# Two layers of token-routed GELU adapters with residual and layer normalization

A Trainium2 kernel in raw Bass, and a series of changes to it. Each change is traced through the code, then its result is given.

The kernel sorts 128 blocks by routed adapter, pads them into 65 pairs, and runs every pair through layer 0 and then layer 1, which makes 130 pairs in the pipeline. SP loads rows and weights and stores rows. TensorE multiplies operands split into a high and a low part, with seven block products for the up projection. ScalarE makes the high parts, seeds PSUM with the biases, applies GELU and squares; VectorE makes the low parts, transposes and adds the products onto the rows; Pool forms block sums and handles the up bias, gamma and beta. Each engine runs its own software pipeline over the pairs, and weights are reloaded only where `c_new` marks a new adapter. Counting semaphores, with thresholds computed from the pair or phase number, order all accesses across engines.

## The inputs

The reference program's inputs, by name, type and shape:

~~~text
x: float32 [128, 128, 1024]
itok_B_1_2: int32 [128]
L0_cond_W_down: float32 [3, 1024, 512]
L0_cond_b_down: float32 [3, 512]
L0_cond_W_up: float32 [3, 512, 1024]
L0_cond_b_up: float32 [3, 1024]
L0_cond_gamma: float32 [3, 1024]
L0_cond_beta: float32 [3, 1024]
L1_cond_W_down: float32 [3, 1024, 512]
L1_cond_b_down: float32 [3, 512]
L1_cond_W_up: float32 [3, 512, 1024]
L1_cond_b_up: float32 [3, 1024]
L1_cond_ln_w: float32 [3, 1024]
L1_cond_ln_b: float32 [3, 1024]
~~~

## The kernel

This version passes the check below.

~~~python
import concourse.bass as bass
import numpy as np
from concourse import mybir
from contextlib import ExitStack
NB = 128
H = 1024
K = 512
NP = NB // 2 + 1
NSLOT = 2 * NP
NPH = 2 * NP
XB = 6
M = 6
EPS = 1e-5
class Pair:
    def __init__(self, c, j=None):
        self.c, self.j = c, j
    def __add__(self, d):
        return Pair(self.c + d, self.j)
    def exists(self):
        return self.j is not None or 0 <= self.c < NPH
    def first(self):
        return self.j is None and self.c == 0
    def layer(self):
        return int(self.c >= NP)
    def times(self, per, plus=0):
        n = per * self.c + plus
        return n if self.j is None else self.j * (per * M) + n
    def slot(self, e):
        return 2 * (self.c % (XB // 2)) + e
    def lap(self, n):
        k = self.c // n + 1
        return k if self.j is None else self.j * (M // n) + k
def routed_adapters(nc, x, xB, itok, Wd, bd, Wu, bu, ga, be, out):
    fp32 = mybir.dt.float32
    fp32r = mybir.dt.float32r
    i32 = mybir.dt.int32
    ALU = mybir.AluOpType
    ACT = mybir.ActivationFunctionType
    ctx = ExitStack()
    with ctx:
        def sb(name, shape, dt=fp32):
            return ctx.enter_context(nc.sbuf_tensor(name, shape, dt))
        def pb(name, shape):
            return ctx.enter_context(nc.psum_tensor(name, shape, fp32))
        def sem(name):
            return ctx.enter_context(nc.semaphore(name))
        wdh = sb("wdh", [128, 8, K], fp32r)
        wdl = sb("wdl", [128, 8, K], fp32r)
        wuh = sb("wuh", [128, 7, 2, K], fp32r)
        wul = sb("wul", [128, 7, 2, K], fp32r)
        rwd = sb("rwd", [128, 2, 2, K])
        rwu = sb("rwu", [128, 2, 2, 2, K])
        cbd = sb("cbd", [128, K])
        cbu = sb("cbu", [128, H])
        cgb = sb("cgb", [128, 2, H])
        xt = sb("xt", [128, XB, H])
        xq = sb("xq", [128, 2, 4, 256])
        xh = sb("xh", [128, 2, H], fp32r)
        xl = sb("xl", [128, 2, H], fp32r)
        hg = sb("hg", [128, 2, K])
        hq = sb("hq", [128, 2, 4, 128])
        hT = sb("hT", [128, 2, K])
        cs = sb("cs", [128, 4, 256])
        hh = sb("hh", [128, 7, 256], fp32r)
        hl = sb("hl", [128, 7, 256], fp32r)
        ys = sb("ys", [128, 2, 4])
        nmean = sb("nmean", [128, 4])
        ssq = sb("ssq", [128, 2, 2, 2])
        var = sb("var", [128, 4])
        rstd = sb("rstd", [128, 4])
        mhalf = sb("mhalf", [128, 1])
        rooth = sb("rooth", [128, 1])
        jf = sb("jf", [128, 1])
        ct = sb("ct", [128, 8])
        ci = sb("ci", [128, 2], i32)
        c_ord = sb("c_ord", [1, NSLOT], i32)
        c_q = sb("c_q", [1, NPH], i32)
        c_new = sb("c_new", [1, NPH], i32)
        rf, tf, kf = (xt[:, 0, (NB + 1) * n:(NB + 1) * (n + 1)] for n in range(3))
        less, z0, z1 = (xt[:, 1, NB * n:NB * (n + 1)] for n in range(3))
        m0, m1, oneh = (xt[:, 2, NSLOT * n:NSLOT * (n + 1)] for n in range(3))
        pD = [pb("pD0", [128, K]), pb("pD1", [128, K])]
        bX = [pb("bX0", [128, K]), pb("bX1", [128, K])]
        bZ = pb("bZ", [128, K])
        xT = pb("xT", [128, H])
        pC = pb("pC", [128, K])
        junk = pC
        zero = xt[:, 3, :]
        it = xt[:, 4, 0:NB + 1].bitcast(i32)
        io = xt[:, 5, 0:NSLOT + 1].bitcast(i32)
        htok = nc.dram_tensor("htok", [2, 128, K], fp32).ap()
        mid = nc.dram_tensor("mid", [NSLOT, 128, H], fp32).ap()
        s_it, s_io, s_id, s_p, s_oh, s_pc, s_ctl = (sem(n) for n in (
            "s_it", "s_io", "s_id", "s_p", "s_oh", "s_pc", "s_ctl"))
        s_rd = [sem(f"s_rd{k}") for k in range(2)]
        s_ru = sem("s_ru")
        f_rd = sem("f_rd")
        f_ru = sem("f_ru")
        s_bd = sem("s_bd")
        s_bu = sem("s_bu")
        s_gb = sem("s_gb")
        s_cb = sem("s_cb")
        s_cg = sem("s_cg")
        s_seen = sem("s_seen")
        s_alone = sem("s_alone")
        s_zero = sem("s_zero")
        s_bits = sem("s_bits")
        s_wdh = sem("s_wdh")
        s_wdl = sem("s_wdl")
        s_wd = [sem(f"s_wd{k}") for k in range(2)]
        s_wuh = sem("s_wuh")
        s_wul = sem("s_wul")
        s_wu = [sem(f"s_wu{k}") for k in range(3)]
        s_sub = sem("s_sub")
        s_xq = [sem(f"s_xq{k}") for k in range(2)]
        s_x = [sem(f"s_x{k}") for k in range(XB)]
        s_st = [sem(f"s_st{k}") for k in range(XB)]
        s_T = sem("s_T")
        s_xh = sem("s_xh")
        s_xl = sem("s_xl")
        s_sd = sem("s_sd")
        s_Da = sem("s_Da")
        s_Db = sem("s_Db")
        s_hg = sem("s_hg")
        s_hs = [sem(f"s_hs{k}") for k in range(2)]
        s_hq = [sem(f"s_hq{k}") for k in range(2)]
        s_H = sem("s_H")
        s_S = sem("s_S")
        s_hh = sem("s_hh")
        s_hl = sem("s_hl")
        s_sx = sem("s_sx")
        s_sz = sem("s_sz")
        s_P = sem("s_P")
        s_v = sem("s_v")
        s_nm = sem("s_nm")
        s_sq = sem("s_sq")
        s_var = sem("s_var")
        s_rs = sem("s_rs")
        s_n = sem("s_n")
        s_z = sem("s_z")
        s_o = sem("s_o")
        def count(eng, s, p, per, plus):
            if p.exists():
                eng.wait_ge(s, p.times(per, plus))
        def steps(eng, body, low, high):
            for c in range(low, M):
                body(Pair(c))
            turns = (NP - 2 - M) // M
            with eng.Fori(0, turns) as j:
                for m in range(M):
                    body(Pair(M + m, j))
            mid_low, mid_high = M + M * turns, NP + 5
            for c in range(mid_low, mid_high):
                body(Pair(c))
            turns = (NPH - 2 - mid_high) // M
            with eng.Fori(0, turns) as j:
                for m in range(M):
                    body(Pair(mid_high + m, j))
            for c in range(mid_high + M * turns, high):
                body(Pair(c))
        def plain_steps(eng, body, low, high):
            for c in range(low, M):
                body(Pair(c))
            turns = (NPH - M) // M
            with eng.Fori(0, turns) as j:
                for m in range(M):
                    body(Pair(M + m, j))
            for c in range(M + M * turns, high):
                body(Pair(c))
        def blocks_landed(eng, p, e):
            if p.layer() == 0:
                eng.wait_ge(s_xq[e], p.times(16, 16))
            else:
                eng.wait_ge(s_xq[e], p.times(64, 64 - 48 * NP))
        def turned(eng, p, e):
            eng.wait_ge(s_T, p.times(2, e + 1 - 2 * NP))
        def new_phase(eng, p):
            return eng.value_load(c_new[0:1, bass.ds(p.times(1), 1)], min_val=0, max_val=1)
        def when_new(eng, p, do):
            if p.first():
                do(p)
            elif p.exists():
                with eng.If(new_phase(eng, p) == 1):
                    do(p)
        class Phases:
            def __init__(self, eng, name):
                self.eng = eng
                self.reg = eng.alloc_register(name)
                eng.reg_mov(self.reg, 0)
            def next(self):
                before = self.eng.snap(self.reg)
                self.eng.reg_add(self.reg, self.reg, 1)
                return before
        b11, b12, b21, b22 = (rwu[:, g, :, n, :] for g in range(2) for n in range(2))
        block = ctx.enter_context(nc.Block())
        @block.sync
        def _(eng):
            eng.dma_start(it[:, 0:NB], itok.rearrange("(a n) -> a n", a=1).broadcast_to([128, NB])).then_inc(s_it, 16)
            eng.dma_start(it[:, NB:NB + 1], itok.rearrange("(n a) -> n a", a=1)).then_inc(s_it, 16)
            eng.wait_ge(s_ctl, 1)
            pd1 = Phases(eng, "sp_pd1")
            pd2 = Phases(eng, "sp_pd2")
            pu = Phases(eng, "sp_pu")
            def adapter(p):
                return bass.ds(eng.value_load(c_q[0:1, bass.ds(p.times(1), 1)], min_val=0, max_val=5), 1)
            def item(p, e):
                s = p.times(2, e - 2 * NP * p.layer())
                return eng.value_load(c_ord[0:1, bass.ds(s, 1)], min_val=0, max_val=NB - 1)
            def quarter(row, c, q):
                eng.wait_ge(f_rd, c * 4 + (q + 1))
                for a in range(4):
                    r = 256 * a + 64 * q
                    eng.dma_start(rwd[32 * a:32 * a + 32, q % 2, :, :],
                                  Wd[row, r:r + 64, :].rearrange("a (k i) n -> (a i) k n", i=32))\
                       .then_inc(s_rd[q % 2], 16)
            def first_weights(p):
                row, c = adapter(p), pd1.next()
                quarter(row, c, 0)
                quarter(row, c, 1)
                count(eng, s_sd, p + -1, 2, 2)
                eng.dma_start(cbd[:, :], bd[row, :].broadcast_to([128, K])).then_inc(s_bd, 16)
            def down_rest(p):
                row, c = adapter(p), pd2.next()
                quarter(row, c, 2)
                quarter(row, c, 3)
            def up_weights(p):
                row, c = adapter(p), pu.next()
                eng.wait_ge(f_ru, c + 1)
                for g in range(2):
                    for a in range(4):
                        r = 128 * a + 64 * g
                        eng.dma_start(rwu[32 * a:32 * a + 32, g, :, :, :].rearrange("p c n k -> p c (n k)"),
                                      Wu[row, r:r + 64, :].rearrange("a (k i) n -> (a i) k n", i=32)).then_inc(s_ru, 16)
            def load_blocks(p, e):
                if not p.exists():
                    return
                if p.layer() == 0:
                    o = item(p, e)
                    count(eng, s_xl, p + -1, 2, e + 1)
                    eng.dma_start(xq[:, e, :, :].rearrange("p b n -> p (b n)"),
                                  xB[bass.ds(o, 1), :, :].rearrange("a p n -> (a p) n")).then_inc(s_xq[e], 16)
                else:
                    o = p.times(2, e - 2 * NP)
                    if (p + -1).layer() == 0:
                        count(eng, s_xl, p + -1, 2, e + 1)
                    else:
                        turned(eng, p + -1, e)
                    for a in range(4):
                        eng.dma_start(xq[32 * a:32 * a + 32, e, :, :],
                                      mid[bass.ds(o, 1), :, 256 * a:256 * a + 256]
                                      .rearrange("a (b j) n -> (a j) b n", j=32)).then_inc(s_xq[e], 16)
            def load_rows(p, e):
                if p.exists():
                    k = p.slot(e)
                    o = item(p, e) if p.layer() == 0 else p.times(2, e - 2 * NP)
                    if (p + -3).exists():
                        eng.wait_ge(s_st[k], (p + -3).lap(3) * 16)
                    eng.dma_start(xt[:, k, :], (x if p.layer() == 0 else mid)[bass.ds(o, 1), :, :]
                                  .rearrange("a p n -> (a p) n")).then_inc(s_x[k], 16)
            def store(p, e):
                if p.exists():
                    k = p.slot(e)
                    o = p.times(2, e) if p.layer() == 0 else item(p, e)
                    if p.layer() == 1 and e == 1:
                        eng.wait_ge(s_st[p.slot(0)], p.lap(3) * 16)
                        eng.sem_inc(s_alone, 1)
                    if p.layer() == 1 and e == 0 and p.j is None and p.c == NPH - 1:
                        eng.wait_ge(s_st[(p + -1).slot(1)], (p + -1).lap(3) * 16)
                    count(eng, s_o, p, 2, e + 1)
                    eng.dma_start((mid if p.layer() == 0 else out)[bass.ds(o, 1), :, :].rearrange("a p n -> (a p) n"),
                                  xt[:, k, :]).then_inc(s_st[k], 16)
            def store_h(p, e):
                if p.exists():
                    if (p + -1).exists():
                        eng.wait_ge(s_hq[e], (p + -1).times(64, 64))
                        eng.sem_inc(s_alone, 1)
                    count(eng, s_hg, p, 2, e + 1)
                    eng.dma_start(htok[e, :, :], hg[:, e, :]).then_inc(s_hs[e], 16)
            def load_h(p, e):
                if p.exists():
                    count(eng, s_H, p + -1, 2, e + 1)
                    eng.sem_inc(s_alone, 1)
                    eng.wait_ge(s_hs[e], p.times(16, 16))
                    for a in range(4):
                        eng.dma_start(hq[32 * a:32 * a + 32, e, :, :],
                                      htok[e, :, 128 * a:128 * a + 128].rearrange("(b j) n -> j b n", j=32))\
                           .then_inc(s_hq[e], 16)
            load_blocks(Pair(0), 0)
            first_weights(Pair(0))
            def step(i):
                v, w, z = i + -1, i + -2, i + -4
                load_h(v, 0)
                store_h(v, 1)
                load_blocks(i + 1, 1)
                load_h(v, 1)
                if not (i + 1).first():
                    when_new(eng, i + 1, first_weights)
                load_rows(w, 0)
                load_rows(w, 1)
                when_new(eng, v, up_weights)
                store(z, 0)
                store_h(i, 0)
                load_blocks(i + 2, 0)
                store(z, 1)
                when_new(eng, i + 1, down_rest)
            steps(eng, step, -1, NPH + 4)
            for k in range(XB):
                p = Pair(NPH - 3 + k // 2)
                eng.wait_ge(s_st[p.slot(k % 2)], p.lap(3) * 16)
        @block.gpsimd
        def _(eng):
            eng.iota(io[:, 0:NSLOT], pattern=[[1, NSLOT]], base=0, channel_multiplier=0).then_inc(s_io, 1)
            eng.iota(io[:, NSLOT:NSLOT + 1], pattern=[[1, 1]], base=0, channel_multiplier=1).then_inc(s_io, 1)
            eng.memset(mhalf[:, :], -0.5).then_inc(s_id, 1)
            eng.memset(rooth[:, :], float(H) ** 0.5).then_inc(s_id, 1)
            eng.memset(zero[:, :], 0.0).then_inc(s_zero, 1)
            eng.wait_ge(s_id, 2)
            eng.wait_ge(s_ctl, 1)
            pg = Phases(eng, "pl_gb")
            pt = Phases(eng, "pl_t1")
            pf = Phases(eng, "pl_tf")
            def adapter(p):
                return bass.ds(eng.value_load(c_q[0:1, bass.ds(p.times(1), 1)], min_val=0, max_val=5), 1)
            def take_bu(p):
                count(eng, s_sx, p + -1, 1, 1)
                eng.dma_start(cbu[:, :], bu[adapter(p), :].broadcast_to([128, H])).then_inc(s_bu, 16)
                c = pt.next()
                eng.wait_ge(s_ru, c * 128 + 128)
                eng.tensor_tensor(b12, b12, b11, ALU.subtract).then_inc(s_sub, 1)
                eng.wait_ge(s_bu, c * 16 + 16)
                eng.tensor_tensor(cbu[:, K:H], cbu[:, K:H], cbu[:, 0:K], ALU.subtract)
            def factors(p):
                c = pf.next()
                eng.wait_ge(s_wul, c * 7 + 2)
                eng.tensor_tensor(b12, b22, b12, ALU.subtract).then_inc(s_sub, 1)
                eng.wait_ge(s_sub, c * 4 + 2)
                eng.tensor_tensor(b11, b12, b11, ALU.subtract).then_inc(s_sub, 1)
            def take_gb(p):
                row = adapter(p)
                count(eng, s_o, p + -1, 2, 2)
                eng.dma_start(cgb[:, 0, :], ga[row, :].broadcast_to([128, H])).then_inc(s_gb, 16)
                eng.dma_start(cgb[:, 1, :], be[row, :].broadcast_to([128, H])).then_inc(s_gb, 16)
                eng.wait_ge(s_gb, pg.next() * 32 + 32)
                eng.tensor_tensor(cgb[:, 0, :], cgb[:, 0, :], rooth[:, 0:1].broadcast_to([128, H]), ALU.mult)
            def norm(p):
                if p.exists():
                    n = 2 * (p.c % 2)
                    count(eng, s_var, p, 1, 1)
                    eng.tensor_tensor(rstd[:, n:n + 2], var[:, n:n + 2], mhalf[:, 0:1].broadcast_to([128, 2]), ALU.pow)\
                       .then_inc(s_rs, 1)
            def shift(p, e):
                if p.exists():
                    k = p.slot(e)
                    count(eng, s_z, p, 2, e + 1)
                    eng.tensor_tensor(xt[:, k, :], xt[:, k, :], cgb[:, 1, :], ALU.add).then_inc(s_o, 1)
            def sums(p):
                if p.exists():
                    a1, a2 = hT[:, 0, 0:256], hT[:, 0, 256:512]
                    b1, b2 = hT[:, 1, 0:256], hT[:, 1, 256:512]
                    count(eng, s_hl, p + -1, 4, 3)
                    count(eng, s_H, p, 2, 2)
                    eng.tensor_tensor(cs[:, 0, :], b1, b2, ALU.add).then_inc(s_S, 1)
                    count(eng, s_S, p, 4, 1)
                    eng.tensor_tensor(cs[:, 1, :], cs[:, 0, :], a1, ALU.subtract).then_inc(s_S, 1)
                    eng.tensor_tensor(cs[:, 2, :], a1, b1, ALU.subtract).then_inc(s_S, 1)
                    count(eng, s_S, p, 4, 2)
                    eng.tensor_tensor(cs[:, 3, :], a2, cs[:, 1, :], ALU.subtract).then_inc(s_S, 1)
            take_gb(Pair(0))
            def step(i):
                u, w, v = i + -3, i + -2, i + -1
                sums(w)
                norm(u + -1)
                shift(u + -1, 0)
                when_new(eng, w, factors)
                shift(u + -1, 1)
                if u.exists():
                    if not u.first():
                        when_new(eng, u, take_gb)
                    eng.drain().then_inc(s_cg, 1)
                if v.exists():
                    when_new(eng, v, take_bu)
                    eng.drain().then_inc(s_cb, 1)
            plain_steps(eng, step, 0, NPH + 4)
        @block.tensor
        def _(eng):
            eng.wait_ge(s_oh, 2)
            eng.matmul(pC[0:1, 0:NSLOT], jf[:, :], oneh[:, :], start=True, stop=True)
            eng.matmul(pC[0:1, NSLOT:2 * NSLOT], rf[:, NB:NB + 1], oneh[:, :], start=False, stop=True,
                       skip_group_check=True).then_inc(s_pc, 1)
            eng.wait_ge(s_zero, 1)
            for bank in pD + bX:
                eng.matmul(bank[:, :], zero[:, 0:128], zero[:, 0:K], start=True, stop=True)
            eng.matmul(bZ[:, :], zero[:, 0:128], zero[:, 0:K], start=True, stop=True).then_inc(s_bits, 1)
            def down(i, e, q):
                if i.exists():
                    if q == 0:
                        count(eng, s_xl, i, 2, e + 1)
                        count(eng, s_sd, i, 2, e + 1)
                    if e == 0 and q % 2 == 0:
                        count(eng, s_wd[q // 2], i, 1, 1)
                    for k in (2 * q, 2 * q + 1):
                        for n, (a, w) in enumerate(((xh, wdh), (xh, wdl), (xl, wdh))):
                            last = eng.matmul(pD[e][:, :], a[:, e, 128 * k:128 * k + 128], w[:, k, :],
                                              start=False, stop=(k == 7 and n == 2), skip_group_check=True)
                    if e == 1:
                        last.then_inc(s_Db, 1)
                    elif q == 3:
                        last.then_inc(s_Da, 1)
            def product(u, n, left, bank, start=False):
                if u.exists():
                    count(eng, s_wu[min(n // 2, 2)], u, 1, 1)
                    for c in range(2):
                        for m, (a, w) in enumerate(((hh, wuh), (hh, wul), (hl, wuh))):
                            last = eng.matmul(bank[:, :], a[:, left, 128 * c:128 * c + 128], w[:, n, c, :],
                                              start=(start and c == 0 and m == 0), stop=(c == 1 and m == 2),
                                              skip_group_check=True)
                    last.then_inc(s_P, 1)
            def step(i):
                u = i + -3
                X = bX[u.c % 2]
                count(eng, s_hl, u, 4, 1)
                count(eng, s_sx, u, 1, 1)
                product(u, 0, 0, X)
                down(i, 0, 0)
                count(eng, s_hl, u, 4, 2)
                count(eng, s_sz, u, 1, 1)
                product(u, 1, 1, bZ)
                down(i, 0, 1)
                count(eng, s_v, u, 7, 1)
                product(u, 2, 2, X)
                down(i, 0, 2)
                count(eng, s_hl, u, 4, 3)
                count(eng, s_v, u, 7, 2)
                product(u, 3, 4, bZ)
                down(i, 0, 3)
                count(eng, s_v, u, 7, 3)
                product(u, 4, 3, X)
                down(i, 1, 0)
                count(eng, s_hl, u, 4, 4)
                count(eng, s_v, u, 7, 4)
                product(u, 5, 5, bZ, True)
                down(i, 1, 1)
                count(eng, s_v, u, 7, 5)
                product(u, 6, 6, X)
                down(i, 1, 2)
                down(i, 1, 3)
            plain_steps(eng, step, 0, NPH + 3)
        @block.scalar
        def _(eng):
            eng.wait_ge(s_ctl, 1)
            pd = [Phases(eng, f"ac_pd{g}") for g in range(2)]
            pg = [Phases(eng, f"ac_pu{g}") for g in range(3)]
            def high_wd(p, c, q):
                count(eng, s_Db, p + -1, 4, q + 1)
                eng.wait_ge(s_rd[q % 2], c * 128 + 64 * (q // 2 + 1))
                eng.activation(wdh[:, 2 * q:2 * q + 2, :], rwd[:, q % 2, :, :], ACT.Copy).then_inc(s_wdh, 1)
            def take_wd_0(p):
                c = pd[0].next()
                eng.wait_ge(s_bd, c * 16 + 16)
                high_wd(p, c, 0)
                high_wd(p, c, 1)
            def take_wd_1(p):
                c = pd[1].next()
                high_wd(p, c, 2)
                high_wd(p, c, 3)
            def high_wu(n, block):
                eng.activation(wuh[:, n, :, :], block, ACT.Copy).then_inc(s_wuh, 1)
            def take_wu_0(p):
                c = pg[0].next()
                count(eng, s_P, p + -1, 7, 2)
                eng.wait_ge(s_ru, c * 128 + 128)
                high_wu(0, b11)
                eng.wait_ge(s_sub, c * 4 + 1)
                high_wu(1, b12)
            def take_wu_1(p):
                c = pg[1].next()
                count(eng, s_P, p + -1, 7, 4)
                eng.wait_ge(s_sub, c * 4 + 2)
                high_wu(2, b12)
                high_wu(3, b22)
            def take_wu_2(p):
                c = pg[2].next()
                eng.wait_ge(s_sub, c * 4 + 3)
                count(eng, s_P, p + -1, 7, 7)
                high_wu(4, b11)
                high_wu(5, b21)
                eng.wait_ge(s_sub, c * 4 + 4)
                high_wu(6, b12)
            def high_x(p, e):
                if p.exists():
                    if p.layer() == 0:
                        blocks_landed(eng, p, e)
                        src = xq[:, e, :, :].rearrange("p b n -> p (b n)")
                    else:
                        turned(eng, p, e)
                        src = xT[:, :]
                    if e == 0:
                        count(eng, s_Da, p + -1, 1, 1)
                    else:
                        count(eng, s_Db, p + -1, 4, 4)
                    eng.activation(xh[:, e, :], src, ACT.Copy).then_inc(s_xh, 1)
            def gelu(p, e):
                if p.exists():
                    if e == 0:
                        count(eng, s_Da, p, 1, 1)
                    else:
                        count(eng, s_Db, p, 4, 4)
                    if (p + -1).exists():
                        eng.wait_ge(s_hs[e], (p + -1).times(16, 16))
                    eng.activation(hg[:, e, :], pD[e][:, :], ACT.Gelu).then_inc(s_hg, 1)
            def seed_d(p, e):
                if p.exists():
                    count(eng, s_hg, p + -1, 2, e + 1)
                    eng.activation(pD[e][:, :], cbd[:, :], ACT.Copy).then_inc(s_sd, 1)
            def seed_x(p):
                if p.exists():
                    count(eng, s_cb, p, 1, 1)
                    count(eng, s_v, p + -2, 7, 7)
                    eng.activation(bX[p.c % 2][:, :], cbu[:, 0:K], ACT.Copy).then_inc(s_sx, 1)
            def seed_z(p):
                if p.exists():
                    count(eng, s_v, p + -1, 7, 6)
                    eng.activation(bZ[:, :], cbu[:, K:H], ACT.Copy).then_inc(s_sz, 1)
            def high_h(w, g):
                u = w + -1
                if w.exists():
                    count(eng, s_P, u, 7, 2 * g + 1)
                    if g == 0:
                        count(eng, s_H, w, 2, 1)
                        dst, src = hh[:, 0, :], hT[:, 0, 0:256]
                    elif g == 3:
                        count(eng, s_H, w, 2, 2)
                        dst, src = hh[:, 5:7, :], hT[:, :, 256:512]
                    else:
                        count(eng, s_S, w, 4, 2 * g)
                        dst, src = hh[:, 2 * g - 1:2 * g + 1, :], cs[:, 2 * g - 2:2 * g, :]
                    eng.activation(dst, src, ACT.Copy).then_inc(s_hh, 1)
            def square(u, e, m):
                if u.exists():
                    b = u.c % 2
                    n = 2 * b + e
                    k = 2 * e + m
                    if m == 0:
                        count(eng, s_nm, u, 2, e + 1)
                    count(eng, s_sq, u, 4, k)
                    eng.activation(junk[:, :], xt[:, u.slot(e), K * m:K * m + K], ACT.Square, bias=nmean[:, n:n + 1],
                                   accum_out=ssq[:, b, m, e:e + 1]).then_inc(s_sq, 1)
            def normal(p, e):
                if p.exists():
                    n, k = 2 * (p.c % 2) + e, p.slot(e)
                    count(eng, s_rs, p, 1, 1)
                    count(eng, s_n, p, 2, e + 1)
                    eng.activation(xt[:, k, :], xt[:, k, :], ACT.Copy, scale=rstd[:, n:n + 1]).then_inc(s_z, 1)
            eng.wait_ge(s_bits, 1)
            def step(i):
                u, w = i + -3, i + -2
                when_new(eng, u, take_wu_2)
                high_x(i, 1)
                when_new(eng, i, take_wd_1)
                gelu(i + -1, 1)
                seed_d(i, 1)
                high_h(w, 0)
                high_h(w, 1)
                when_new(eng, w, take_wu_0)
                normal(u + -1, 0)
                high_x(i + 1, 0)
                gelu(i, 0)
                high_h(w, 2)
                normal(u + -1, 1)
                seed_z(w)
                seed_x(w)
                when_new(eng, i + 1, take_wd_0)
                seed_d(i + 1, 0)
                when_new(eng, w, take_wu_1)
                square(u, 0, 0)
                square(u, 0, 1)
                high_h(w, 3)
                square(u, 1, 0)
                square(u, 1, 1)
            steps(eng, step, -1, NPH + 4)
        @block.vector
        def _(eng):
            chain = [0]
            def link(ins):
                chain[0] += 1
                ins.then_inc(s_p, 1)
                eng.wait_ge(s_p, chain[0])
            n0, n1, par0, par1, own, pos, edge = (ct[:, n:n + 1] for n in range(7))
            eng.wait_ge(s_it, 32)
            eng.wait_ge(s_io, 2)
            eng.tensor_copy(jf[:, :], io[:, NSLOT:NSLOT + 1]).then_inc(s_oh, 1)
            link(eng.tensor_scalar(tf[:, :], it[:, :], 0.0, 3.0, ALU.is_lt, ALU.mult))
            link(eng.tensor_tensor(tf[:, :], tf[:, :], it[:, :], ALU.add))
            link(eng.tensor_scalar(rf[:, :], tf[:, :], 0.0, 2.0, ALU.max, ALU.min))
            eng.tensor_scalar(z0[:, :], rf[:, 0:NB], 0.0, None, ALU.is_equal).then_inc(s_p, 1)
            eng.tensor_scalar(z1[:, :], rf[:, 0:NB], 1.0, None, ALU.is_equal).then_inc(s_p, 1)
            eng.scalar_tensor_tensor(out=kf[:, 0:NB], in0=rf[:, 0:NB], scalar=float(NB), in1=io[:, 0:NB],
                                     op0=ALU.mult, op1=ALU.add).then_inc(s_p, 1)
            chain[0] += 3
            link(eng.scalar_tensor_tensor(out=own, in0=rf[:, NB:NB + 1], scalar=float(NB),
                                          in1=io[:, NSLOT:NSLOT + 1], op0=ALU.mult, op1=ALU.add))
            eng.reduce_sum(n0, z0[:, :], mybir.AxisListType.X).then_inc(s_p, 1)
            eng.reduce_sum(n1, z1[:, :], mybir.AxisListType.X).then_inc(s_p, 1)
            chain[0] += 2
            link(eng.tensor_scalar(less[:, :], kf[:, 0:NB], own, None, ALU.is_lt))
            eng.tensor_copy(ci[:, :], ct[:, 0:2]).then_inc(s_p, 1)
            chain[0] += 1
            link(eng.reduce_sum(pos, less[:, :], mybir.AxisListType.X))
            link(eng.tensor_scalar(ci[:, :], ci[:, :], 1, None, ALU.bitwise_and))
            link(eng.tensor_copy(ct[:, 2:4], ci[:, :]))
            eng.tensor_scalar(m0[:, :], io[:, 0:NSLOT], n0, par0, ALU.is_ge, ALU.mult).then_inc(s_p, 1)
            chain[0] += 1
            link(eng.tensor_scalar(edge, n1, n0, par0, ALU.add, ALU.add))
            eng.tensor_tensor(m0[:, :], io[:, 0:NSLOT], m0[:, :], ALU.subtract).then_inc(s_p, 1)
            chain[0] += 1
            link(eng.tensor_scalar(m1[:, :], io[:, 0:NSLOT], edge, par1, ALU.is_ge, ALU.mult))
            link(eng.tensor_tensor(m0[:, :], m0[:, :], m1[:, :], ALU.subtract))
            eng.tensor_scalar(oneh[:, :], m0[:, :], float(NB - 1), pos, ALU.min, ALU.is_equal).then_inc(s_oh, 1)
            eng.wait_ge(s_pc, 1)
            heads = pC[0:1, NSLOT:2 * NSLOT].rearrange("p (n two) -> p n two", two=2)[:, :, 0]
            eng.tensor_copy(c_ord[:, :], pC[0:1, 0:NSLOT])
            eng.tensor_copy(c_q[:, 0:NP], heads)
            eng.memset(c_new[:, 0:1], 1)
            link(eng.tensor_scalar(c_q[:, NP:NPH], heads, 3.0, None, ALU.add))
            eng.tensor_tensor(c_new[:, 1:NPH], c_q[:, 1:NPH], c_q[:, 0:NPH - 1], ALU.not_equal).then_inc(s_ctl, 1)
            eng.sem_inc(f_rd, 2)
            eng.sem_inc(f_ru, 1)
            eng.wait_ge(s_ctl, 1)
            pd = [Phases(eng, f"ve_pd{g}") for g in range(2)]
            pg = [Phases(eng, f"ve_pu{g}") for g in range(3)]
            def low_wd(c, q):
                eng.wait_ge(s_wdh, c * 4 + (q + 1))
                s = slice(2 * q, 2 * q + 2)
                eng.tensor_tensor(wdl[:, s, :], rwd[:, q % 2, :, :], wdh[:, s, :].bitcast(fp32), ALU.subtract)\
                   .then_inc(s_wdl, 1)
                eng.wait_ge(s_wdl, c * 4 + (q + 1))
                eng.sem_inc(f_rd, 1)
            def take_wd_0(p):
                c = pd[0].next()
                low_wd(c, 0)
                low_wd(c, 1)
            def take_wd_1(p):
                c = pd[1].next()
                low_wd(c, 2)
                low_wd(c, 3)
            def low_wu(c, n, block):
                eng.wait_ge(s_wuh, c + (n + 1))
                eng.tensor_tensor(wul[:, n, :, :], block, wuh[:, n, :, :].bitcast(fp32), ALU.subtract)\
                   .then_inc(s_wul, 1)
            def take_wu_0(p):
                c = pg[0].next()
                low_wu(c * 7, 0, b11)
                low_wu(c * 7, 1, b12)
                eng.wait_ge(s_wul, c * 7 + 2)
                eng.sem_inc(s_seen, 1)
            def take_wu_1(p):
                c = pg[1].next()
                low_wu(c * 7, 2, b12)
                low_wu(c * 7, 3, b22)
                eng.wait_ge(s_sub, c * 4 + 3)
                eng.tensor_tensor(b12, b21, b12, ALU.subtract).then_inc(s_sub, 1)
                eng.wait_ge(s_wul, c * 7 + 4)
                eng.sem_inc(s_seen, 1)
            def take_wu_2(p):
                c = pg[2].next()
                low_wu(c * 7, 4, b11)
                low_wu(c * 7, 5, b21)
                low_wu(c * 7, 6, b12)
                eng.wait_ge(s_wul, c * 7 + 7)
                eng.sem_inc(f_ru, 1)
            def ready(p, s):
                if p.exists():
                    eng.sem_inc(s, 1)
            def transpose_x(p, e):
                if p.exists() and p.layer() == 1:
                    blocks_landed(eng, p, e)
                    if e == 0:
                        count(eng, s_xl, p + -1, 2, 2)
                    else:
                        count(eng, s_xl, p, 2, 1)
                    eng.transpose(xT[:, :].rearrange("p (k b j) -> p k b j", b=4, j=32),
                                  xq[:, e, :, :].rearrange("p b (k i) -> p k b i", i=32)).then_inc(s_T, 1)
            def low_x(p, e):
                if p.exists():
                    src = xT[:, :] if p.layer() == 1 else xq[:, e, :, :].rearrange("p b n -> p (b n)")
                    count(eng, s_xh, p, 2, e + 1)
                    eng.tensor_tensor(xl[:, e, :], src, xh[:, e, :].bitcast(fp32), ALU.subtract).then_inc(s_xl, 1)
            def transpose_h(p, e):
                if p.exists():
                    eng.wait_ge(s_hq[e], p.times(64, 64))
                    count(eng, s_S, p + -1, 4, 4)
                    count(eng, s_hl, p + -1, 4, 4)
                    eng.transpose(hT[:, e, :].rearrange("p (k b j) -> p k b j", b=4, j=32),
                                  hq[:, e, :, :].rearrange("p b (k i) -> p k b i", i=32)).then_inc(s_H, 1)
            def low_h(w, g):
                if w.exists():
                    if g == 0:
                        blocks, src = hl[:, 0, :], hT[:, 0, 0:256]
                        high = hh[:, 0, :]
                    elif g == 3:
                        blocks, src, high = hl[:, 5:7, :], hT[:, :, 256:512], hh[:, 5:7, :]
                    else:
                        n = 2 * g - 1
                        blocks, high = hl[:, n:n + 2, :], hh[:, n:n + 2, :]
                        src = cs[:, n - 1:n + 1, :]
                    count(eng, s_hh, w, 4, g + 1)
                    eng.tensor_tensor(blocks, src, high.bitcast(fp32), ALU.subtract).then_inc(s_hl, 1)
            def half(u, e, n):
                return xt[:, u.slot(e), K * n:K * n + K]
            def onto(u, n, bank, e, m):
                if u.exists():
                    if n < 3:
                        eng.wait_ge(s_x[u.slot(e)], u.lap(3) * 16)
                    count(eng, s_P, u, 7, n)
                    eng.tensor_tensor(half(u, e, m), bank[:, :], half(u, e, m), ALU.add).then_inc(s_v, 1)
            def last_onto(u, n, bank, e, m, after):
                if u.exists():
                    b = u.c % 2
                    if after is not None:
                        count(eng, s_v, u, 7, after)
                    count(eng, s_P, u, 7, n)
                    eng.scalar_tensor_tensor(out=half(u, e, m), in0=bank[:, :], scalar=1.0, in1=half(u, e, m),
                                             op0=ALU.mult, op1=ALU.add,
                                             accum_out=ys[:, b, 2 * e + m:2 * e + m + 1]).then_inc(s_v, 1)
            def mean(u, e, n):
                if u.exists():
                    b = u.c % 2
                    count(eng, s_v, u, 7, n)
                    eng.tensor_scalar(nmean[:, 2 * b + e:2 * b + e + 1], ys[:, b, 2 * e:2 * e + 1],
                                      ys[:, b, 2 * e + 1:2 * e + 2], -1.0 / H, ALU.add, ALU.mult).then_inc(s_nm, 1)
            def variance(u):
                if u.exists():
                    b = u.c % 2
                    count(eng, s_sq, u, 4, 4)
                    eng.scalar_tensor_tensor(out=var[:, 2 * b:2 * b + 2], in0=ssq[:, b, 0, :], scalar=H * EPS,
                                             in1=ssq[:, b, 1, :], op0=ALU.add, op1=ALU.add).then_inc(s_var, 1)
            def scale(u, e):
                if u.exists():
                    n, k = 2 * (u.c % 2) + e, u.slot(e)
                    count(eng, s_sq, u, 4, 2 * e + 2)
                    count(eng, s_cg, u, 1, 1)
                    eng.scalar_tensor_tensor(out=xt[:, k, :], in0=xt[:, k, :], scalar=nmean[:, n:n + 1],
                                             in1=cgb[:, 0, :], op0=ALU.add, op1=ALU.mult).then_inc(s_n, 1)
            def step(i):
                u, w = i + -3, i + -2
                X = bX[u.c % 2]
                transpose_h(w, 0)
                transpose_h(w, 1)
                onto(u, 1, X, 0, 0)
                low_x(i, 1)
                when_new(eng, u, take_wu_2)
                ready(u, s_wu[2])
                when_new(eng, i, take_wd_1)
                ready(i, s_wd[1])
                onto(u, 2, bZ, 1, 1)
                low_h(w, 0)
                variance(u + -1)
                scale(u + -1, 0)
                onto(u, 3, X, 0, 1)
                transpose_x(i + 1, 0)
                low_h(w, 1)
                when_new(eng, w, take_wu_0)
                ready(w, s_wu[0])
                last_onto(u, 4, bZ, 0, 1, 3)
                scale(u + -1, 1)
                last_onto(u, 5, X, 1, 1, 2)
                low_x(i + 1, 0)
                last_onto(u, 6, bZ, 0, 0, 1)
                mean(u, 0, 6)
                when_new(eng, i + 1, take_wd_0)
                ready(i + 1, s_wd[0])
                transpose_x(i + 1, 1)
                low_h(w, 2)
                when_new(eng, w, take_wu_1)
                ready(w, s_wu[1])
                last_onto(u, 7, X, 1, 0, None)
                mean(u, 1, 7)
                low_h(w, 3)
            steps(eng, step, -1, NPH + 4)
_OUT = ((NB, 128, H), "float32")
def kernel(x, itok_B_1_2, L0_cond_W_down, L0_cond_b_down, L0_cond_W_up, L0_cond_b_up, L0_cond_gamma, L0_cond_beta,
           L1_cond_W_down, L1_cond_b_down, L1_cond_W_up, L1_cond_b_up, L1_cond_ln_w, L1_cond_ln_b):
    import concourse.bacc as bacc
    from concourse.bass_utils import run_bass_kernel_spmd
    given = {
        "x": x,
        "xB": np.asarray(x).reshape(NB, 128, 4, 8, 32).transpose(0, 2, 4, 3, 1).reshape(NB, 128, H),
        "itok": itok_B_1_2,
        "Wd": np.concatenate([L0_cond_W_down, L1_cond_W_down]),
        "bd": np.concatenate([L0_cond_b_down, L1_cond_b_down]),
        "Wu": np.concatenate([L0_cond_W_up, L1_cond_W_up]),
        "bu": np.concatenate([L0_cond_b_up, L1_cond_b_up]),
        "ga": np.concatenate([L0_cond_gamma, L1_cond_ln_w]),
        "be": np.concatenate([L0_cond_beta, L1_cond_ln_b]),
    }
    nc = bacc.Bacc("TRN2", target_bir_lowering=False, num_devices=1)
    arrays, args = {}, []
    for name, a in given.items():
        a = np.ascontiguousarray(a)
        arrays[f"in_{name}"] = a
        args.append(nc.dram_tensor(f"in_{name}", a.shape, mybir.dt.from_np(a.dtype), kind="ExternalInput").ap())
    out = nc.dram_tensor("out_0", _OUT[0], mybir.dt.from_np(np.dtype(_OUT[1])), kind="ExternalOutput").ap()
    routed_adapters(nc, *args, out)
    r = run_bass_kernel_spmd(nc, [arrays], core_ids=[0])
    return r.results[0]["out_0"]
~~~

## The check

Each version is built for the chip and then run in the instruction-level simulator with its race detector on. The run must end, and the outputs must be finite and agree with the reference within bounds. A version can fail by a data race (a PSUM bank conflict among them), a semaphore race, a deadlock, NaN or inf, wrong values, a read of memory that it has not written, or a refusal by the build. The simulator fills memory that was never written with NaN and refuses most reads of bytes that still belong to an earlier tile.

## Change 1, to the kernel above

~~~diff
--- before.py
+++ after.py
@@ -456,9 +456,10 @@
                 eng.activation(wdh[:, 2 * q:2 * q + 2, :], rwd[:, q % 2, :, :], ACT.Copy).then_inc(s_wdh, 1)
             def take_wd_0(p):
                 c = pd[0].next()
-                eng.wait_ge(s_bd, c * 16 + 16)
                 high_wd(p, c, 0)
                 high_wd(p, c, 1)
+                eng.wait_ge(s_bd, c * 16 + 16)
+                eng.sem_inc(s_seen, 1)
             def take_wd_1(p):
                 c = pd[1].next()
                 high_wd(p, c, 2)
@@ -514,7 +515,6 @@
                     eng.activation(pD[e][:, :], cbd[:, :], ACT.Copy).then_inc(s_sd, 1)
             def seed_x(p):
                 if p.exists():
-                    count(eng, s_cb, p, 1, 1)
                     count(eng, s_v, p + -2, 7, 7)
                     eng.activation(bX[p.c % 2][:, :], cbu[:, 0:K], ACT.Copy).then_inc(s_sx, 1)
             def seed_z(p):
~~~

The `s_bd` wait in `take_wd_0` moves behind both `high_wd` calls and is followed by an increment of `s_seen`, and `seed_x` drops its wait on `s_cb`. Two things are to be checked: whether every `seed_d` read of `cbd` follows the landing of its own bias row, and whether every `seed_x` read of `cbu[:, 0:K]` follows the `bu` DMA of its phase.

`seed_d(i + 1, 0)` stands directly behind `when_new(eng, i + 1, take_wd_0)` in the Scalar step, and the seed for `e == 1` comes one step later. SP adds 16 to `s_bd` per phase, and `take_wd_0` still waits for `c * 16 + 16`, now after two copies that read `rwd` and not `cbd`. Every seed of the phase therefore follows its row. The row itself waits on `count(eng, s_sd, p + -1, 2, 2)`, which seeds earlier on Scalar fill, so no circle forms. No line waits on `s_seen`.

For pair p, Pool runs `take_bu` in step p + 1, with its wait on `s_bu` at `c * 16 + 16`, and closes with `eng.drain()`. A drain, by the Trainium skill's PSUM page, waits until the engine is idle. `sums(p)` follows in step p + 2 and raises `s_S` to 4p + 4. Scalar's `high_h(w, 1)` and `high_h(w, 2)` wait for 4w + 2 and 4w + 4, and both precede `seed_z(w)` and `seed_x(w)`. The chain from the DMA through Pool and `s_S` orders both reads of `cbu` without `s_cb`.

Verdict: it passes the check.

Result: the version passed the check.

## Change 2, to the kernel above

~~~diff
--- before.py
+++ after.py
@@ -92,7 +92,7 @@
         mid = nc.dram_tensor("mid", [NSLOT, 128, H], fp32).ap()
         s_it, s_io, s_id, s_p, s_oh, s_pc, s_ctl = (sem(n) for n in (
             "s_it", "s_io", "s_id", "s_p", "s_oh", "s_pc", "s_ctl"))
-        s_rd = [sem(f"s_rd{k}") for k in range(2)]
+        s_rd = [sem(f"s_rd{k}") for k in range(3)]
         s_ru = sem("s_ru")
         f_rd = sem("f_rd")
         f_ru = sem("f_ru")
@@ -158,6 +158,11 @@
                     body(Pair(mid_high + m, j))
             for c in range(mid_high + M * turns, high):
                 body(Pair(c))
+        def halves(begin, end):
+            def body(i):
+                end(i + -1)
+                begin(i)
+            return body
         def plain_steps(eng, body, low, high):
             for c in range(low, M):
                 body(Pair(c))
@@ -206,6 +211,12 @@
             def item(p, e):
                 s = p.times(2, e - 2 * NP * p.layer())
                 return eng.value_load(c_ord[0:1, bass.ds(s, 1)], min_val=0, max_val=NB - 1)
+            def first_half(row, c):
+                eng.wait_ge(f_rd, c * 4 + 2)
+                for a in range(4):
+                    eng.dma_start(rwd[32 * a:32 * a + 32, :, :, :].rearrange("p q c n -> p (q c) n"),
+                                  Wd[row, 256 * a:256 * a + 128, :].rearrange("a (k i) n -> (a i) k n", i=32))\
+                       .then_inc(s_rd[0], 16)
             def quarter(row, c, q):
                 eng.wait_ge(f_rd, c * 4 + (q + 1))
                 for a in range(4):
@@ -303,6 +314,8 @@
                 load_blocks(i + 2, 0)
                 store(z, 1)
                 when_new(eng, i + 1, down_rest)
+                if (i + 1).first():
+                    up_weights(i + 1)
             steps(eng, step, -1, NPH + 4)
             for k in range(XB):
                 p = Pair(NPH - 3 + k // 2)
@@ -335,6 +348,8 @@
                 eng.tensor_tensor(b12, b22, b12, ALU.subtract).then_inc(s_sub, 1)
                 eng.wait_ge(s_sub, c * 4 + 2)
                 eng.tensor_tensor(b11, b12, b11, ALU.subtract).then_inc(s_sub, 1)
+                eng.wait_ge(s_wul, c * 7 + 3)
+                eng.tensor_tensor(b12, b21, b12, ALU.subtract).then_inc(s_sub, 1)
             def take_gb(p):
                 row = adapter(p)
                 count(eng, s_o, p + -1, 2, 2)
@@ -552,14 +567,15 @@
                     count(eng, s_n, p, 2, e + 1)
                     eng.activation(xt[:, k, :], xt[:, k, :], ACT.Copy, scale=rstd[:, n:n + 1]).then_inc(s_z, 1)
             eng.wait_ge(s_bits, 1)
-            def step(i):
-                u, w = i + -3, i + -2
-                when_new(eng, u, take_wu_2)
+            def begin(i):
                 high_x(i, 1)
-                when_new(eng, i, take_wd_1)
                 gelu(i + -1, 1)
                 seed_d(i, 1)
-                high_h(w, 0)
+                high_h(i + -2, 0)
+                when_new(eng, i + -3, take_wu_2)
+                when_new(eng, i, take_wd_1)
+            def end(i):
+                u, w = i + -3, i + -2
                 high_h(w, 1)
                 when_new(eng, w, take_wu_0)
                 normal(u + -1, 0)
@@ -577,7 +593,7 @@
                 high_h(w, 3)
                 square(u, 1, 0)
                 square(u, 1, 1)
-            steps(eng, step, -1, NPH + 4)
+            steps(eng, halves(begin, end), -1, NPH + 5)
         @block.vector
         def _(eng):
             chain = [0]
@@ -657,8 +673,6 @@
                 c = pg[1].next()
                 low_wu(c * 7, 2, b12)
                 low_wu(c * 7, 3, b22)
-                eng.wait_ge(s_sub, c * 4 + 3)
-                eng.tensor_tensor(b12, b21, b12, ALU.subtract).then_inc(s_sub, 1)
                 eng.wait_ge(s_wul, c * 7 + 4)
                 eng.sem_inc(s_seen, 1)
             def take_wu_2(p):
@@ -741,22 +755,24 @@
                     count(eng, s_cg, u, 1, 1)
                     eng.scalar_tensor_tensor(out=xt[:, k, :], in0=xt[:, k, :], scalar=nmean[:, n:n + 1],
                                              in1=cgb[:, 0, :], op0=ALU.add, op1=ALU.mult).then_inc(s_n, 1)
-            def step(i):
+            def begin(i):
                 u, w = i + -3, i + -2
-                X = bX[u.c % 2]
                 transpose_h(w, 0)
                 transpose_h(w, 1)
-                onto(u, 1, X, 0, 0)
+                onto(u, 1, bX[u.c % 2], 0, 0)
                 low_x(i, 1)
+                onto(u, 2, bZ, 1, 1)
                 when_new(eng, u, take_wu_2)
                 ready(u, s_wu[2])
                 when_new(eng, i, take_wd_1)
                 ready(i, s_wd[1])
-                onto(u, 2, bZ, 1, 1)
                 low_h(w, 0)
+            def end(i):
+                u, w = i + -3, i + -2
+                X = bX[u.c % 2]
+                onto(u, 3, X, 0, 1)
                 variance(u + -1)
                 scale(u + -1, 0)
-                onto(u, 3, X, 0, 1)
                 transpose_x(i + 1, 0)
                 low_h(w, 1)
                 when_new(eng, w, take_wu_0)
@@ -776,7 +792,7 @@
                 last_onto(u, 7, X, 1, 0, None)
                 mean(u, 1, 7)
                 low_h(w, 3)
-            steps(eng, step, -1, NPH + 4)
+            steps(eng, halves(begin, end), -1, NPH + 5)
 _OUT = ((NB, 128, H), "float32")
 def kernel(x, itok_B_1_2, L0_cond_W_down, L0_cond_b_down, L0_cond_W_up, L0_cond_b_up, L0_cond_gamma, L0_cond_beta,
            L1_cond_W_down, L1_cond_b_down, L1_cond_W_up, L1_cond_b_up, L1_cond_ln_w, L1_cond_ln_b):
~~~

The Scalar and Vector steps are split into `begin` and `end`, the third `b12` subtraction moves to `factors`, an `up_weights` call is added for the first pair, and the unused helper `first_half` appears. Two things are to be checked: whether the last `b12` overwrite in `factors` follows every read of the old block, and whether each `up_weights` call can have its `f_ru` wait met.

In `factors`, `b12` holds `b22 - b12` once `s_sub` is 4c + 2. Its readers are Scalar's `high_wu(2, b12)`, Vector's `low_wu(c * 7, 2, b12)` and Pool's own `b11` subtraction. `low_wu` waits for `s_wuh` at 7c + 3 before it raises `s_wul` to 7c + 3, and the `b11` subtraction is issued just ahead on Pool over the same partitions. The overwrite waits for 7c + 3, so it follows the readers on Scalar and Vector.

`up_weights` numbers its calls with `pu`. Pair 0 calls it at i = -1 with c = 0, and again at i = 1 through `when_new(eng, v, up_weights)` with c = 1. Vector's first `eng.sem_inc(f_ru, 1)` meets the wait for 1. The wait for 2 needs the end of Vector's `take_wu_2` for pair 0, in `begin(3)`.

Vector must first finish `end(2)`, where `low_x(i + 1, 0)` for pair 3 waits for `s_xh` at 7 and only 6 exist. Scalar's seventh `high_x` waits for `s_xq[0]` at 64 and has 48. The missing 16 come from `load_blocks(i + 2, 0)` of SP step 1, behind the blocked call. SP waits for Vector, Vector for Scalar, and Scalar for SP.

Verdict: it deadlocks.

Result: the version deadlocked.

~~~text
DeadlockException: Deadlock detected!
simulate(): machine quiescent with 7 timeline(s) still parked — deadlock:
  Core 0: ACT waits for SP, SP waits for DVE, DVE waits for ACT.
  The program has branches, so an instruction said to be still to come may never run.
  Core 0: ACT is stuck at I-15433 (EventSemaphore, just before kernel.py:516): s_xq0 (Sem132) is 48 and must be >= 64. SP I-650 (DMACopy, kernel.py:251) would add 16, but comes 22 instructions after I-29807, where SP is stuck; 81 more instructions would add to it.
  Core 0: SP is stuck at I-29807 (FusedRegOps, just before kernel.py:243): f_ru (Sem112) is 1 and must be >= 2. DVE I-22481 (EventSemaphore, just before kernel.py:183) would add 1, but comes 36 instructions after I-22395, where DVE is stuck; 33 more instructions would add to it.
[cut]
~~~

## Change 3, to the kernel above

This one passes the check and is taken as given; a later change starts from it.

~~~diff
--- before.py
+++ after.py
@@ -92,7 +92,7 @@
         mid = nc.dram_tensor("mid", [NSLOT, 128, H], fp32).ap()
         s_it, s_io, s_id, s_p, s_oh, s_pc, s_ctl = (sem(n) for n in (
             "s_it", "s_io", "s_id", "s_p", "s_oh", "s_pc", "s_ctl"))
-        s_rd = [sem(f"s_rd{k}") for k in range(2)]
+        s_rd = [sem(f"s_rd{k}") for k in range(3)]
         s_ru = sem("s_ru")
         f_rd = sem("f_rd")
         f_ru = sem("f_ru")
@@ -158,6 +158,11 @@
                     body(Pair(mid_high + m, j))
             for c in range(mid_high + M * turns, high):
                 body(Pair(c))
+        def halves(begin, end):
+            def body(i):
+                end(i + -1)
+                begin(i)
+            return body
         def plain_steps(eng, body, low, high):
             for c in range(low, M):
                 body(Pair(c))
~~~

## Change 4, on top of change 3

This one passes the check and is taken as given; later changes start from it.

~~~diff
--- before.py
+++ after.py
@@ -211,17 +211,22 @@
             def item(p, e):
                 s = p.times(2, e - 2 * NP * p.layer())
                 return eng.value_load(c_ord[0:1, bass.ds(s, 1)], min_val=0, max_val=NB - 1)
+            def first_half(row, c):
+                eng.wait_ge(f_rd, c * 4 + 2)
+                for a in range(4):
+                    eng.dma_start(rwd[32 * a:32 * a + 32, :, :, :].rearrange("p q c n -> p (q c) n"),
+                                  Wd[row, 256 * a:256 * a + 128, :].rearrange("a (k i) n -> (a i) k n", i=32))\
+                       .then_inc(s_rd[0], 16)
             def quarter(row, c, q):
                 eng.wait_ge(f_rd, c * 4 + (q + 1))
                 for a in range(4):
                     r = 256 * a + 64 * q
                     eng.dma_start(rwd[32 * a:32 * a + 32, q % 2, :, :],
                                   Wd[row, r:r + 64, :].rearrange("a (k i) n -> (a i) k n", i=32))\
-                       .then_inc(s_rd[q % 2], 16)
+                       .then_inc(s_rd[q - 1], 16)
             def first_weights(p):
                 row, c = adapter(p), pd1.next()
-                quarter(row, c, 0)
-                quarter(row, c, 1)
+                first_half(row, c)
                 count(eng, s_sd, p + -1, 2, 2)
                 eng.dma_start(cbd[:, :], bd[row, :].broadcast_to([128, K])).then_inc(s_bd, 16)
             def down_rest(p):
@@ -302,12 +307,15 @@
                     when_new(eng, i + 1, first_weights)
                 load_rows(w, 0)
                 load_rows(w, 1)
-                when_new(eng, v, up_weights)
+                if not v.first():
+                    when_new(eng, v, up_weights)
                 store(z, 0)
                 store_h(i, 0)
                 load_blocks(i + 2, 0)
                 store(z, 1)
                 when_new(eng, i + 1, down_rest)
+                if (i + 1).first():
+                    up_weights(i + 1)
             steps(eng, step, -1, NPH + 4)
             for k in range(XB):
                 p = Pair(NPH - 3 + k // 2)
@@ -340,6 +348,8 @@
                 eng.tensor_tensor(b12, b22, b12, ALU.subtract).then_inc(s_sub, 1)
                 eng.wait_ge(s_sub, c * 4 + 2)
                 eng.tensor_tensor(b11, b12, b11, ALU.subtract).then_inc(s_sub, 1)
+                eng.wait_ge(s_wul, c * 7 + 3)
+                eng.tensor_tensor(b12, b21, b12, ALU.subtract).then_inc(s_sub, 1)
             def take_gb(p):
                 row = adapter(p)
                 count(eng, s_o, p + -1, 2, 2)
@@ -370,21 +380,19 @@
                     eng.tensor_tensor(cs[:, 2, :], a1, b1, ALU.subtract).then_inc(s_S, 1)
                     count(eng, s_S, p, 4, 2)
                     eng.tensor_tensor(cs[:, 3, :], a2, cs[:, 1, :], ALU.subtract).then_inc(s_S, 1)
-            take_gb(Pair(0))
             def step(i):
-                u, w, v = i + -3, i + -2, i + -1
+                u, w = i + -3, i + -2
                 sums(w)
                 norm(u + -1)
+                if w.exists():
+                    when_new(eng, w, take_bu)
+                    eng.drain().then_inc(s_cb, 1)
                 shift(u + -1, 0)
                 when_new(eng, w, factors)
                 shift(u + -1, 1)
                 if u.exists():
-                    if not u.first():
-                        when_new(eng, u, take_gb)
+                    when_new(eng, u, take_gb)
                     eng.drain().then_inc(s_cg, 1)
-                if v.exists():
-                    when_new(eng, v, take_bu)
-                    eng.drain().then_inc(s_cb, 1)
             plain_steps(eng, step, 0, NPH + 4)
         @block.tensor
         def _(eng):
@@ -457,13 +465,14 @@
             pg = [Phases(eng, f"ac_pu{g}") for g in range(3)]
             def high_wd(p, c, q):
                 count(eng, s_Db, p + -1, 4, q + 1)
-                eng.wait_ge(s_rd[q % 2], c * 128 + 64 * (q // 2 + 1))
+                eng.wait_ge(s_rd[max(q - 1, 0)], c * 64 + 64)
                 eng.activation(wdh[:, 2 * q:2 * q + 2, :], rwd[:, q % 2, :, :], ACT.Copy).then_inc(s_wdh, 1)
             def take_wd_0(p):
                 c = pd[0].next()
-                eng.wait_ge(s_bd, c * 16 + 16)
                 high_wd(p, c, 0)
                 high_wd(p, c, 1)
+                eng.wait_ge(s_bd, c * 16 + 16)
+                eng.sem_inc(s_seen, 1)
             def take_wd_1(p):
                 c = pd[1].next()
                 high_wd(p, c, 2)
@@ -519,11 +528,11 @@
                     eng.activation(pD[e][:, :], cbd[:, :], ACT.Copy).then_inc(s_sd, 1)
             def seed_x(p):
                 if p.exists():
-                    count(eng, s_cb, p, 1, 1)
                     count(eng, s_v, p + -2, 7, 7)
                     eng.activation(bX[p.c % 2][:, :], cbu[:, 0:K], ACT.Copy).then_inc(s_sx, 1)
             def seed_z(p):
                 if p.exists():
+                    count(eng, s_cb, p, 1, 1)
                     count(eng, s_v, p + -1, 7, 6)
                     eng.activation(bZ[:, :], cbu[:, K:H], ACT.Copy).then_inc(s_sz, 1)
             def high_h(w, g):
@@ -557,14 +566,15 @@
                     count(eng, s_n, p, 2, e + 1)
                     eng.activation(xt[:, k, :], xt[:, k, :], ACT.Copy, scale=rstd[:, n:n + 1]).then_inc(s_z, 1)
             eng.wait_ge(s_bits, 1)
-            def step(i):
-                u, w = i + -3, i + -2
-                when_new(eng, u, take_wu_2)
+            def begin(i):
                 high_x(i, 1)
-                when_new(eng, i, take_wd_1)
                 gelu(i + -1, 1)
                 seed_d(i, 1)
-                high_h(w, 0)
+                high_h(i + -2, 0)
+                when_new(eng, i + -3, take_wu_2)
+                when_new(eng, i, take_wd_1)
+            def end(i):
+                u, w = i + -3, i + -2
                 high_h(w, 1)
                 when_new(eng, w, take_wu_0)
                 normal(u + -1, 0)
@@ -582,7 +592,7 @@
                 high_h(w, 3)
                 square(u, 1, 0)
                 square(u, 1, 1)
-            steps(eng, step, -1, NPH + 4)
+            steps(eng, halves(begin, end), -1, NPH + 5)
         @block.vector
         def _(eng):
             chain = [0]
@@ -662,8 +672,6 @@
                 c = pg[1].next()
                 low_wu(c * 7, 2, b12)
                 low_wu(c * 7, 3, b22)
-                eng.wait_ge(s_sub, c * 4 + 3)
-                eng.tensor_tensor(b12, b21, b12, ALU.subtract).then_inc(s_sub, 1)
                 eng.wait_ge(s_wul, c * 7 + 4)
                 eng.sem_inc(s_seen, 1)
             def take_wu_2(p):
~~~

## Change 5, on top of change 4

~~~diff
--- before.py
+++ after.py
@@ -754,22 +754,24 @@
                     count(eng, s_cg, u, 1, 1)
                     eng.scalar_tensor_tensor(out=xt[:, k, :], in0=xt[:, k, :], scalar=nmean[:, n:n + 1],
                                              in1=cgb[:, 0, :], op0=ALU.add, op1=ALU.mult).then_inc(s_n, 1)
-            def step(i):
+            def begin(i):
                 u, w = i + -3, i + -2
-                X = bX[u.c % 2]
                 transpose_h(w, 0)
                 transpose_h(w, 1)
-                onto(u, 1, X, 0, 0)
+                onto(u, 1, bX[u.c % 2], 0, 0)
                 low_x(i, 1)
+                onto(u, 2, bZ, 1, 1)
                 when_new(eng, u, take_wu_2)
                 ready(u, s_wu[2])
                 when_new(eng, i, take_wd_1)
                 ready(i, s_wd[1])
-                onto(u, 2, bZ, 1, 1)
                 low_h(w, 0)
+            def end(i):
+                u, w = i + -3, i + -2
+                X = bX[u.c % 2]
+                onto(u, 3, X, 0, 1)
                 variance(u + -1)
                 scale(u + -1, 0)
-                onto(u, 3, X, 0, 1)
                 transpose_x(i + 1, 0)
                 low_h(w, 1)
                 when_new(eng, w, take_wu_0)
@@ -789,7 +791,7 @@
                 last_onto(u, 7, X, 1, 0, None)
                 mean(u, 1, 7)
                 low_h(w, 3)
-            steps(eng, step, -1, NPH + 4)
+            steps(eng, halves(begin, end), -1, NPH + 5)
 _OUT = ((NB, 128, H), "float32")
 def kernel(x, itok_B_1_2, L0_cond_W_down, L0_cond_b_down, L0_cond_W_up, L0_cond_b_up, L0_cond_gamma, L0_cond_beta,
            L1_cond_W_down, L1_cond_b_down, L1_cond_W_up, L1_cond_b_up, L1_cond_ln_w, L1_cond_ln_b):
~~~

The Vector step is split into `begin` and `end` run through `halves`, with the second `onto` ahead of `take_wu_2` and the third ahead of `variance` and `scale`. Two things are to be checked: whether the `s_P` counts awaited by the moved `onto` calls can be reached without later Vector work, and whether `end(i + -1)` covers every pair once across the `steps` loops.

`onto(u, 2, bZ, 1, 1)` waits for `s_P` at 7u + 2, the end of `product(u, 1, 1, bZ)` in TensorE step i = u + 3. Ahead of that product TensorE needs `s_hl` at 4u + 2, `s_sx`, `s_sz` and `s_wu[0]` of u, and for `down(i, 0, 0)` also `s_xl`, `s_sd` and `s_wd[0]` of i. All come from `end(i - 1)` or earlier. `s_wu[2]` and `s_wd[1]`, which Vector now raises after this call, serve products 4 to 6 and quarters 2 and 3. `onto(u, 3, X, 0, 1)` needs product 2, which adds `s_v` at 7u + 1 from the first `onto` and `s_wu[1]` from `end(i - 1)`. Neither wait depends on later Vector work.

`steps` runs i over -1 to 5, 6 to 59, 60 to 69, 70 to 123 and 124 to 134. `end` thus runs for -2 to 133 and `begin` for -1 to 134, each index once. `end(-2)` and `begin(134)` name only pairs outside 0 to 129, so they emit nothing. Inside the loops Vector's pairs run from 6 - 1 - 4 = 1 to 59, then from 70 - 1 - 4 = 65 to 123, so `exists` and `layer` answer rightly.

Verdict: it passes the check.

Result: the version passed the check.

## Change 6, on top of change 4

~~~diff
--- before.py
+++ after.py
@@ -528,11 +528,11 @@
                     eng.activation(pD[e][:, :], cbd[:, :], ACT.Copy).then_inc(s_sd, 1)
             def seed_x(p):
                 if p.exists():
+                    count(eng, s_cb, p, 1, 1)
                     count(eng, s_v, p + -2, 7, 7)
                     eng.activation(bX[p.c % 2][:, :], cbu[:, 0:K], ACT.Copy).then_inc(s_sx, 1)
             def seed_z(p):
                 if p.exists():
-                    count(eng, s_cb, p, 1, 1)
                     count(eng, s_v, p + -1, 7, 6)
                     eng.activation(bZ[:, :], cbu[:, K:H], ACT.Copy).then_inc(s_sz, 1)
             def high_h(w, g):
@@ -754,22 +754,24 @@
                     count(eng, s_cg, u, 1, 1)
                     eng.scalar_tensor_tensor(out=xt[:, k, :], in0=xt[:, k, :], scalar=nmean[:, n:n + 1],
                                              in1=cgb[:, 0, :], op0=ALU.add, op1=ALU.mult).then_inc(s_n, 1)
-            def step(i):
+            def begin(i):
                 u, w = i + -3, i + -2
-                X = bX[u.c % 2]
                 transpose_h(w, 0)
                 transpose_h(w, 1)
-                onto(u, 1, X, 0, 0)
+                onto(u, 1, bX[u.c % 2], 0, 0)
                 low_x(i, 1)
+                onto(u, 2, bZ, 1, 1)
                 when_new(eng, u, take_wu_2)
                 ready(u, s_wu[2])
                 when_new(eng, i, take_wd_1)
                 ready(i, s_wd[1])
-                onto(u, 2, bZ, 1, 1)
                 low_h(w, 0)
+            def end(i):
+                u, w = i + -3, i + -2
+                X = bX[u.c % 2]
+                onto(u, 3, X, 0, 1)
                 variance(u + -1)
                 scale(u + -1, 0)
-                onto(u, 3, X, 0, 1)
                 transpose_x(i + 1, 0)
                 low_h(w, 1)
                 when_new(eng, w, take_wu_0)
@@ -789,7 +791,7 @@
                 last_onto(u, 7, X, 1, 0, None)
                 mean(u, 1, 7)
                 low_h(w, 3)
-            steps(eng, step, -1, NPH + 4)
+            steps(eng, halves(begin, end), -1, NPH + 5)
 _OUT = ((NB, 128, H), "float32")
 def kernel(x, itok_B_1_2, L0_cond_W_down, L0_cond_b_down, L0_cond_W_up, L0_cond_b_up, L0_cond_gamma, L0_cond_beta,
            L1_cond_W_down, L1_cond_b_down, L1_cond_W_up, L1_cond_b_up, L1_cond_ln_w, L1_cond_ln_b):
~~~

The `s_cb` wait moves from `seed_z` to `seed_x`, and the Vector step is split into `begin` and `end` run through `halves`, with two `onto` calls placed earlier. Two things are to be checked: whether the `seed_z` read of `cbu[:, K:H]` follows the subtraction in `take_bu`, and whether the `s_P` counts awaited by the moved `onto` calls can be reached.

In Scalar's `end`, `seed_z(w)` is issued ahead of `seed_x(w)`. It reads `cbu[:, K:H]` and keeps only `count(eng, s_v, p + -1, 7, 6)`, which waits for nothing at pair 0. Pool's step 2 runs `sums(w)`, then `take_bu`, then the drain for pair 0. The `s_S` counts 2 and 4 that `high_h(w, 1)` and `high_h(w, 2)` await thus come from instructions ahead of `take_bu`. `take_wu_0` waits for `s_sub` at 1, but that increment sits on the `b12` subtraction, ahead of `eng.wait_ge(s_bu, c * 16 + 16)`.

With every earlier Scalar wait met, the `bu` DMA can still be writing `cbu` and the subtraction need not have begun. The wait on `s_cb` comes only with the next seed. `seed_z` can read bytes under write, and a chip could seed `bZ` with stale values.

The moved `onto` calls await products 1 and 2 of u. Those need `s_hl` at 4u + 2, `s_wu[0]`, `s_wu[1]`, both seeds and the inputs of `down(i, 0, 0)`, all issued by `end(i - 1)`, and `s_v` at 7u + 1 from the first `onto`. They can be reached; the unordered read remains.

Verdict: it fails with a data race.

Result: the version failed with a data race.

~~~text
RaceCondition: Single-core race (core 0)
READ(cbu) without proper synchronization with prior op WRITE(cbu) that updates s_bu to 16, but this READ only waited on s_bu >= 0. The prior op is SDMA packets on SWDGE queue 0 (qPoolDynamic) engines 0,1,2,3,4,5,6,7,8,9,10,11,12,13,14,15 (#0 on engine 0).
Prior Instruction I-10239 :  PL DMACopy out=[dt.float32@cbu_set:[[1024, 128], [1, 1024]], R64[Pool_bcreg0_lo:Pool_bcreg0_hi]] in=[dt.float32@in_bu_set:R[Pool_tmp_10237][[0, 128], [1, 1024]], R64[Pool_bcreg0_lo:Pool_bcreg0_hi]] queue=qPoolDynamic mode=Copy oob_is_err=True cce_op=AluOpType.bypass single_packet=False ant_dge_precooked=False  update:S[s_bu]+=16
[cut]
~~~
